# A change to a kernel

A Trainium2 kernel in raw Bass. Each change is traced through the code before it is run; then its result is given, and at the end why.

## The inputs

The reference program's inputs, by name, type and shape:

~~~text
L0_attn_x: float32 [16, 1024, 256]
L0_attn_W_omega: float32 [256, 256]
L0_attn_b_omega: float32 [256]
L0_attn_log_scale: float32 [256]
L0_attn_ln_gamma: float32 [1024]
L0_attn_ln_beta: float32 [1024]
L0_attn_W1: float32 [512, 1024]
L0_attn_b1: float32 [512]
L0_attn_W2: float32 [256, 512]
L0_attn_b2: float32 [256]
L0_ffn_W1: float32 [1024, 256]
L0_ffn_b1: float32 [1024]
L0_ffn_W2: float32 [256, 1024]
L0_ffn_b2: float32 [256]
~~~

## The kernel

This version passes the check below. Parts that the changes do not touch are left out, as marked.

~~~python
from contextlib import ExitStack
import concourse.bass as bass
from concourse import mybir
ALU = mybir.AluOpType
ACT = mybir.ActivationFunctionType
AX = mybir.AxisListType
F32 = mybir.dt.float32
F16 = mybir.dt.float16
BF16 = mybir.dt.bfloat16
U32 = mybir.dt.uint32
ABSMAX = bass.bass_isa.ReduceOp.absmax
P = 128
# ... lines 13 to 20 left out
def phase_mixer_layer(nc, x, w_omega, b_omega, log_scale, ln_gamma, ln_beta, w1, b1, w2, b2,
                      f_w1, f_b1, f_w2, f_b2, pos_table, out):
    BATCH, SEQ, D = x.shape
    E1, C = w1.shape
    F = f_w1.shape[0]
    CH = 512
    NT = CH // P
    CHUNKS = BATCH * SEQ // CH
    KD, KC, KE, KF = D // P, C // P, E1 // P, F // P
    PER_SEQ = SEQ // CH
    assert PER_SEQ == 2 and KD == 2 and C == 4 * D and KE == 4 and KF == 8
    SLOTS = 4
    LAG = 3
# ... lines 34 to 36 left out
    with ctx:
        def sb(name, shape, dt=F32):
            return ctx.enter_context(nc.sbuf_tensor(name, shape, dt))
        def sem(name):
            return ctx.enter_context(nc.semaphore(name))
# ... lines 42 to 46 left out
        wo_hi = sb("wo_hi", [P, KD, D], F16)
        wo_lo = sb("wo_lo", [P, KD, D], F16)
        w1_hi = sb("w1_hi", [P, KC, E1], F16)
        w1_lo = sb("w1_lo", [P, KC, E1], F16)
        w2_hi = sb("w2_hi", [P, KE, D], F16)
        w2_lo = sb("w2_lo", [P, KE, D], F16)
        fw1_t = sb("fw1_t", [P, KD, F], F16)
        fw2_t = sb("fw2_t", [P, KF, D], F16)
# ... lines 55 to 66 left out
        fb1 = sb("fb1", [P, KF])
        relu_bias = sb("relu_bias", [P, KF])
# ... lines 69 to 107 left out
        turned1 = sb("turned1", [P, 2, KD, CH], F16)
# ... lines 109 to 118 left out
        mr_carry = sb("mr_carry", [P, KD, 1])
        mi_carry = sb("mi_carry", [P, KD, 1])
        rr = sb("rr", [P, KD, CH])
        ri = sb("ri", [P, KD, CH])
        qa = sb("qa", [P, KD, CH])
        qb = sb("qb", [P, KD, CH])
        xs = qb[:, :, :].rearrange("p k n -> p (k n)").rearrange("p (t d) -> p t d", d=D)
        sqr = sb("sqr", [P, KD, CH])
        rb = sb("rb", [P, CH])
        q_hi = sqr[:, 1, 0:CH // 2].bitcast(F16)
        q_lo = sqr[:, 1, CH // 2:CH].bitcast(F16)
        ones_h = sb("ones_h", [P, P], F16)
        turned2 = sb("turned2", [P, 2, KD, CH], F16)
# ... lines 132 to 139 stand in the diff
        ch = arena[:, 0:16 * KB].bitcast(F16).rearrange("p (b k n) -> p b k n", b=2, k=KC)
        cl = arena[:, 16 * KB:32 * KB].bitcast(F16).rearrange("p (b k n) -> p b k n", b=2, k=KC)
        z = arena[:, 32 * KB:40 * KB].rearrange("p (k n) -> p k n", k=KE)
        gh = arena[:, 40 * KB:44 * KB].bitcast(F16).rearrange("p (k n) -> p k n", k=KE)
        gl = arena[:, 44 * KB:48 * KB].bitcast(F16).rearrange("p (k n) -> p k n", k=KE)
        rf = arena[:, 48 * KB:56 * KB].rearrange("p (k n) -> p k n", k=SLOTS)
        rh = arena[:, 56 * KB:60 * KB].bitcast(F16).rearrange("p (k n) -> p k n", k=SLOTS)
        rl = arena[:, 60 * KB:64 * KB].bitcast(F16).rearrange("p (k n) -> p k n", k=SLOTS)
        w1_in = arena[:, 32 * KB:48 * KB].rearrange("p (m c) -> p m c", m=KE)
        w1_halves = [arena[:, 8 * KB:16 * KB].rearrange("p (m c) -> p m c", m=KE // 2),
                     x1[:, :, :, :].rearrange("p b t d -> p (b t d)").rearrange("p (m c) -> p m c", m=KE // 2)]
        w1_gamma = [w1_halves[m // 2][:, m % 2] for m in range(KE)]
        gamma_rows = arena[:, 16 * KB:20 * KB]
        beta_rows = arena[:, 20 * KB:24 * KB]
        w_tmp = arena[:, 24 * KB:28 * KB]
        fw2_in = arena[:, 48 * KB:56 * KB].rearrange("p (m f) -> p m f", m=KD)
        fw1_in = arena[:, 56 * KB:64 * KB].rearrange("p (m d) -> p m d", m=KF)
        fw1_signs = x1[:, :, :, :].rearrange("p b t d -> p (b t d)").bitcast(F16)\
            .rearrange("p (s m d) -> p s m d", s=2, m=KF)
        fw2_signs = arena[:, 56 * KB:64 * KB].bitcast(F16).rearrange("p (s m f) -> p s m f", s=2, m=KD)
# ... lines 160 to 162 left out
        ps = ctx.enter_context(nc.psum_tensor("ps", [P, 8, CH], F32))
        ps_rows_a = ps[:, 0:2, :].rearrange("p b (t d) -> p (b t) d", d=D)
# ... lines 165 to 176 left out
        p_fw2 = sem("p_fw2")
# ... lines 178 to 199 left out
        p_tern = sem("p_tern")
# ... lines 201 to 203 left out
        p_plain = sem("p_plain")
# ... lines 205 to 223 left out
        rr_done, ri_done = sem("rr_done"), sem("ri_done")
        ch_done = [sem(f"ch_done{i}") for i in range(4)]
        cl_done = [sem(f"cl_done{i}") for i in range(4)]
# ... lines 227 to 234 left out
        gh_done = [sem(f"gh_done{m}") for m in range(KE)]
        gl_done = [sem(f"gl_done{m}") for m in range(KE)]
        w2_done, x1_done = sem("w2_done"), sem("x1_done")
        bn2_done, mv2_done, ve2_done = sem("bn2_done"), sem("mv2_done"), sem("ve2_done")
        rs2_done, xs2_done = sem("rs2_done"), sem("xs2_done")
        h2_done, l2_done = sem("h2_done"), sem("l2_done")
        turn2_begun, turned2_done = sem("turn2_begun"), sem("turned2_done")
        h1_done, l1_done = sem("h1_done"), sem("l1_done")
        turn1_begun, turned1_done = sem("turn1_begun"), sem("turned1_done")
        f1_done = sem("f1_done")
        relu_done = sem("relu_done")
        rh_done = sem("rh_done")
# ... lines 247 to 252 stand in the diff
                if not isinstance(even, int):
                    for plus in range(7):
                        self.value(1, plus)
                    for plus in (0, 16, 32, 48):
                        self.value(8, plus)
            def value(self, times, plus):
                if isinstance(self.even, int):
                    return times * self.even + plus
                if (times, plus) not in self.held:
                    self.held[times, plus] = self.eng.snap(self.eng.to_reg(self.even * times + plus))
                return self.held[times, plus]
        class Step:
# ... lines 265 to 269 left out
        class Chunk:
            def __init__(self, counts, more):
                self.counts, self.more = counts, more
                self.index = counts.even + more
                self.b = more % 2
            def exists(self):
                return not isinstance(self.index, int) or 0 <= self.index < CHUNKS
# ... lines 277 to 279 left out
        def need(eng, s, c, back=0):
            wait(eng, s, c.counts.value(1, c.more + 1 - back))
        def need_dma(eng, pair, c, back=0):
            wait(eng, pair[c.b], c.counts.value(8, 8 * (c.more - c.b - back) + 16))
        def need_sum(eng, s, c, back=0):
            wait(eng, s, c.counts.value(16, 16 * (c.more + 1 - back)))
        def mixer_rows(c):
            if c.index == 0:
                return ps_rows_first
            return ps_rows_last if c.index == CHUNKS - 1 else ps_rows_b
        def need_turned1(eng, index):
            wait(eng, turned1_done, 16 * NT * (index - 1))
        def need_turned(eng, c, back=0):
            wait(eng, turned2_done, c.counts.value(16 * NT, 16 * NT * (c.more + 1 - back)))
        def need_block(eng, s, m, c, back=0):
            wait(eng, s, c.counts.value(KF, KF * (c.more - back) + m + 1))
# ... lines 296 to 310 left out
        FIRST_SIGNS = 1 + KC + KE // 2
        for k in range(KD):
            for half in range(2):
                groups.append(([(fw1_signs, 4 * half + m, k) for m in range(4)],
                               fw1_t[:, k, 512 * half:512 * half + 512], None, None))
        for k in range(0, KF, 2):
            groups.append(([(fw2_signs, m, k + i) for i in range(2) for m in range(KD)],
                           fw2_t[:, k:k + 2, :].rearrange("p k e -> p (k e)"), None, None))
        SIGN_GROUPS = range(FIRST_SIGNS, len(groups))
        FW1_TURNED = FIRST_SIGNS + 2 * KD
        group_banks = [0] + [(1, 4, 5, 6, 0)[n % 5] for n in range(KC)] + [0, 1]
        group_banks += [n % 2 for n in range(len(SIGN_GROUPS))]
        def group_out(eng, n):
# ... lines 324 to 327 left out
            else:
                eng.wait_ge(p_plain, n - FIRST_SIGNS + 1)
# ... lines 330 to 338 left out
        def _(sp):
# ... lines 340 to 347 left out
            sp.dma_start(fw2_in, f_w2.rearrange("(m p) f -> p m f", p=P)).then_inc(p_fw2, 16)
# ... lines 349 to 351 left out
            def step(s):
                if (c := s.chunk(0)) and c.index < CHUNKS - 1:
                    need(sp, h2_done, c)
                    need(sp, l2_done, c)
                    need_block(sp, f1_done, KF - 1, c, 1)
                    sp.sem_inc(turn2_begun, 1)
                    for j in range(NT):
                        sp.dma_start(turned2[:, :, :, j * P:(j + 1) * P].rearrange("p i k n -> p (i k) n"),
                                     rows2[:, j].rearrange("p i d -> p (i d)"), transpose=True).then_inc(turned2_done, 16)
                if (c := s.chunk(3)) and c.index >= 2:
# ... lines 362 to 368 left out
                if c := s.chunk(4):
                    need(sp, scaled_done, c, 2)
                    sp.dma_start(x_rows[:, c.b], x_v[c.index]).then_inc(x_loaded[c.b], 16)
                if (c := s.chunk(0)) and c.index < CHUNKS - 1:
                    need_dma(sp, x1_biased, c)
                    sp.dma_start(out_v[c.index], x1[:, c.b]).then_inc(stored[c.b], 16)
            run(sp, step, -2)
            last = Chunk(Counts(sp, CHUNKS - 2), 1)
            for half in range(2):
                need(sp, out_done, last, 0 if half == 0 else -1)
                sp.dma_start(out_v[last.index][:, 2 * half:2 * half + 2],
                             x1[:, last.b, 2 * half:2 * half + 2]).then_inc(stored[last.b], 16)
# ... lines 381 to 385 left out
        def _(pool):
# ... lines 387 to 397 left out
            def retrieve(c):
# ... lines 399 to 403 left out
                pool.dma_start(ri[:, :, :], qb[:, :, :], accum_op=ALU.add).then_inc(ri_done, 16)
# ... lines 405 to 410 left out
            def output_sum(c):
                need(pool, out_done, c)
                pool.dma_start(out_v[c.index], x1[:, c.b], accum_op=ALU.add).then_inc(added[c.b], 16)
            def inverse_std_2(c):
                need(pool, ve2_done, c)
                pool.tensor_tensor(rs2[:, :], ve2[:, :], minus_half[:, :], ALU.pow).then_inc(rs2_done, 1)
            def inverse_std_context(c):
                need(pool, cve_done, c)
                need(pool, spread_done, c, 1)
                pool.tensor_tensor(crs[:, :], cve[:, :], minus_half[:, :], ALU.pow).then_inc(crs_done, 1)
            def step(s):
                before, now, nxt, ahead, far = s.chunk(-1), s.chunk(0), s.chunk(1), s.chunk(2), s.chunk(3)
                if nxt and not now:
                    square_lo(nxt, ahead)
                if ahead:
# ... lines 426 to 431 stand in the diff
                    inverse_std_1(far)
                if now:
# ... lines 434 to 447 stand in the diff
                need_sum(pool, q2_done, c)
                need(pool, cl_done[3], c)
                pool.tensor_tensor(sqr[:, 0], sqr[:, 0], sqr[:, 1], ALU.add).then_inc(q_done, 1)
            def square_lo(c, after):
                if after:
                    need(pool, frac_done, after)
                need(pool, q_done, c)
                need(pool, qh_done, c)
                pool.tensor_tensor(q_lo, sqr[:, 0], q_hi, ALU.subtract).then_inc(ql_done, 1)
            def product_imag_sin(c):
                need(pool, mi_done, c)
                need(pool, sin_done, c)
                need(pool, sumr_done, c)
                need_sum(pool, rr_done, c, 1)
                pool.tensor_tensor(qa[:, :, :], mi[:, :, :], sn[:, :, :], ALU.mult).then_inc(qa_done, 1)
            first, second = first_chunks(pool)
# ... lines 464 to 468 left out
            inverse_std_1(second)
# ... lines 470 to 476 left out
        def _(act):
# ... lines 478 to 491 left out
            def normalise_1(c):
                need(act, t1_done, c, 1) if c.index < 3 else need(act, l1_done, c, 3)
                need(act, lean1_done, c)
                if c.index > 1:
                    need_sum(act, ri_done, c, 2)
# ... lines 497 to 500 left out
            def normalise_2(c):
                need(act, h2_done, c, 1)
                need(act, l2_done, c, 1)
                need_turned1(act, min(c.index + 2, CHUNKS - 1))
# ... lines 505 to 509 left out
            def whole_turns(c):
                need(act, y_done, c)
                need_sum(act, q2_done, c, 1)
                act.activation(turn[:, :, :], ph[:, :, :], ACT.Identity, bias=rounder[:, 0:1]).then_inc(turn_done, 1)
            def output(c):
                need_block(act, f2_done, KF - 1, c)
                need(act, xs2_done, c)
                need_dma(act, stored, c)
                act.activation(x1[:, c.b], ps_rows_a, ACT.Copy, scale=down[:, 4:5]).then_inc(out_done, 1)
            def sine(c):
                need(act, frac_done, c)
                need_sum(act, ri_done, c, 1)
# ... lines 522 to 530 left out
            def context_hi(c, part, src):
                need(act, w1_done[KE - 1], c, 2)
                act.copy(ch[:, c.b, 2 * part:2 * part + 2], src).then_inc(ch_done[part], 1)
# ... lines 534 to 538 left out
            def retrieved_real_hi(c):
                need_sum(act, rr_done, c)
                context_hi(c, 2, rr[:, :, :])
            def retrieved_imag_hi(c):
                need_sum(act, ri_done, c)
                context_hi(c, 3, ri[:, :, :])
# ... lines 545 to 571 left out
            def second_hi(c):
                need(act, xs2_done, c)
                need_turned(act, c, 1)
                act.copy(rows2[:, :, 0], xs2[:, :, :]).then_inc(h2_done, 1)
# ... lines 576 to 583 left out
            def relu(c, m):
                need_block(act, f1_done, m, c)
                if m >= SLOTS:
                    need_block(act, rl_done, m - SLOTS, c)
                else:
                    need_block(act, rl_done, m + SLOTS, c, 1)
                act.activation(rf[:, m % SLOTS], ps[:, 4 + m % KE], ACT.Relu, scale=relu_scale[:, 0:1],
                               bias=relu_bias[:, m:m + 1]).then_inc(relu_done, 1)
            def relu_hi(c, m):
                need_block(act, relu_done, m, c)
                if m >= SLOTS:
                    need_block(act, f2_done, m - SLOTS, c)
                else:
                    need_block(act, f2_done, m + SLOTS, c, 1)
                act.copy(rh[:, m % SLOTS], rf[:, m % SLOTS]).then_inc(rh_done, 1)
            def last_mixer(before, now, last):
                sums_hi(last)
                output(before)
# ... lines 602 to 610 left out
                for m in range(KF):
                    if m == KF - 2:
                        normalise_2(last)
                    relu(now, m)
                    relu_hi(now, m)
                act.wait_ge(t1_done, 3)
                need_block(act, f1_done, KF - 1, now)
                act.copy(h2, ps[:, 2:4]).then_inc(h2_done, 1)
            def step(s):
                before, now, nxt, ahead, far = s.chunk(-1), s.chunk(0), s.chunk(1), s.chunk(2), s.chunk(3)
                if now and not ahead:
                    if nxt:
                        last_mixer(before, now, nxt)
                    else:
                        output(before)
                        for m in range(KF):
                            relu(now, m)
                            relu_hi(now, m)
# ... lines 629 to 638 left out
                if before:
                    output(before)
# ... lines 641 to 644 left out
                    normalise_2(now)
                if ahead:
                    cosine(ahead)
                if nxt and not now:
                    for n in W2_GROUPS:
                        group_hi(n)
                    for n in W2_GROUPS:
                        group_lo(n)
                if now:
                    second_hi(now)
                if far:
                    normalise_1(far)
                if ahead:
# ... lines 658 to 673 stand in the diff
                    for n in SIGN_GROUPS[:4]:
# ... lines 675 to 685 stand in the diff
                if now:
                    relu_hi(now, 2)
                    relu(now, 3)
                    relu_hi(now, 3)
                    relu(now, 4)
                if nxt and now:
                    gelu(nxt, 3)
                    gelu_hi(nxt, 3)
                if now:
                    relu(now, 5)
                    relu_hi(now, 4)
                if ahead:
                    square_imag(ahead)
                if now:
                    relu(now, 6)
                if ahead:
                    retrieved_real_hi(ahead)
                if now:
                    relu_hi(now, 5)
                    relu_hi(now, 6)
                if ahead:
                    retrieved_imag_hi(ahead)
# ... lines 708 to 716 stand in the diff
                tiles, hi, lo, scale = groups[n]
                act.wait_ge(p_turned, n + 1)
                if lo is None:
                    act.copy(hi, ps[:, group_banks[n], :]).then_inc(p_plain, 1)
                else:
                    act.activation(hi, ps[:, group_banks[n], :], ACT.Copy,
                                   scale=up[:, scale:scale + 1]).then_inc(p_hi, 1)
            def group_lo(n):
                tiles, hi, lo, scale = groups[n]
                act.wait_ge(p_less, n)
                act.activation(lo, ps[:, group_banks[n], :], ACT.Copy,
                               scale=up[:, scale:scale + 1]).then_inc(p_lo, 1)
            def row_square(m):
# ... lines 730 to 734 left out
            first, second = first_chunks(act)
# ... lines 736 to 738 left out
            group_hi(0)
# ... lines 740 to 751 left out
            for i, (s, w) in enumerate(((p_fw1, fw1_in), (p_fw2, fw2_in))):
# ... lines 753 to 760 left out
            group_hi(1)
# ... lines 762 to 764 left out
            normalise_1(second)
            for n in range(2, 6):
                group_hi(n)
# ... lines 768 to 770 left out
            first_turned(second)
            first_hi(second)
            for n in range(6, 1 + KC):
                group_hi(n)
# ... lines 775 to 784 left out
        def _(pe):
# ... lines 786 to 793 left out
            def omega(c):
                if c.index < 2:
                    need(pe, xh_done, c)
                    need(pe, xl_done, c)
                else:
                    need_turned1(pe, c.index)
# ... lines 800 to 807 left out
            def context_stats(c, after):
                for part in range(4):
                    need(pe, ch_done[part], c)
                    need(pe, cl_done[part], c)
# ... lines 812 to 820 left out
                for j in range(NT):
                    for src in (q_hi, q_lo):
                        last = pe.matmul(ps[:, 3, NT + j:NT + j + 1], src[:, j * P:(j + 1) * P], ones_h[:, 0:1],
                                         start=(src is q_hi), stop=(src is q_lo))
                last.then_inc(stats_done, 1)
            def spread(c):
                need(pe, crs_done, c)
                for j in range(NT):
                    last = pe.transpose(ps[:, 2, j * P:(j + 1) * P], crs[:, j:j + 1].to_broadcast([P, P]), ident[:, :])
                last.then_inc(spread_done, 1)
            def hidden(c, m):
                if c.index == 1:
                    need(pe, z_done[m], c, 1)
                    if m >= 2:
                        need(pe, x1_done, c, 1)
                elif m < 2:
# ... lines 837 to 848 stand in the diff
            def ffn_in(c, m, after):
                if m == 0 and c.index < CHUNKS - 1:
                    need_turned(pe, c)
                elif m == 0:
                    need(pe, h2_done, c)
# ... lines 854 to 860 stand in the diff
                    need(pe, z_done[m], after)
                else:
                    need_block(pe, relu_done, m + KE, c, 1)
                passes = [(a, k) for k in range(KD) for a in (h2, l2)]
                for i, (a, k) in enumerate(passes):
                    last = pe.matmul(ps[:, 4 + m % KE], fw1_t[:, k, m * P:(m + 1) * P], a[:, k],
                                     start=(i == 0), stop=(i == len(passes) - 1))
                last.then_inc(f1_done, 1)
# ... lines 869 to 882 stand in the diff
                    need_block(pe, relu_done, KE + 1, before)
                if not before:
                    pe.wait_ge(p_lo, W2_GROUPS[-1])
                for m in range(KE):
                    need(pe, gh_done[m], c)
                    need(pe, gl_done[m], c)
                if c.index == CHUNKS - 1:
                    need(pe, rbs_done, c)
                    need(pe, csq_done, c)
                rows = mixer_rows(c)
                for j in range(NT):
                    passes = [(a, w, m) for m in range(KE) for a, w in ((gh, w2_hi), (gh, w2_lo), (gl, w2_hi))]
                    for i, (a, w, m) in enumerate(passes):
                        last = pe.matmul(rows[:, j], a[:, m, j * P:(j + 1) * P], w[:, m],
                                         start=(i == 0), stop=(i == len(passes) - 1))
                last.then_inc(w2_done, 1)
# ... lines 899 to 905 left out
            def step(s):
                now, nxt, ahead, far = s.chunk(0), s.chunk(1), s.chunk(2), s.chunk(3)
                if nxt:
                    hidden(nxt, 0)
                    if not now:
                        for n in W2_GROUPS:
                            turn_group(n)
                    hidden(nxt, 1)
                    context_stats(nxt, ahead)
                    if not now:
                        for n in W2_GROUPS:
                            less_hi(n)
                if nxt:
                    hidden(nxt, 2)
# ... lines 920 to 936 stand in the diff
                        ffn_in(now, m, nxt)
                        if nxt and m == KE - 1:
# ... lines 939 to 948 stand in the diff
                        ffn_in(now, m, nxt)
                    if m == 5 and far:
                        omega(far)
                    if now and m >= LAG:
                        ffn_out(now, m - LAG)
                if nxt:
                    mixer_out(nxt, now)
                if now:
                    for m in range(KF - LAG, KF):
                        ffn_out(now, m)
            def bank_free(n):
                used = [i for i in range(n) if group_banks[i] == group_banks[n]]
                if used:
                    group_out(pe, used[-1])
            def turn_group(n):
# ... lines 964 to 971 left out
                for q, (src, m, k) in enumerate(tiles):
                    to, tile = ps[:, group_banks[n], q * P:(q + 1) * P], src[:, m, k * P:(k + 1) * P]
                    if scale in (1, 2):
                        last = pe.matmul(to, tile, ident[:, :], start=(q == 0), stop=False, skip_group_check=True)
# ... lines 976 to 978 left out
            def turn_signs(n):
                tiles = groups[n][0]
                pe.wait_ge(p_tern, 2 if n < FW1_TURNED else 4)
                bank_free(n)
                for q, (src, m, k) in enumerate(tiles):
                    to = ps[:, group_banks[n], q * P:(q + 1) * P]
                    pe.matmul(to, src[:, 0, m, k * P:(k + 1) * P], ident_h, start=True, stop=False)
                    last = pe.matmul(to, src[:, 1, m, k * P:(k + 1) * P], minus_ident_h, start=False, stop=True)
                last.then_inc(p_turned, 1)
            def less_hi(n):
                tiles, hi, lo, scale = groups[n]
                pe.wait_ge(p_hi, n + 1)
                pe.matmul(ps[:, group_banks[n], :], minus_down[:, scale - 1], hi, start=False, stop=True,
                          skip_group_check=True).then_inc(p_less, 1)
# ... lines 993 to 998 left out
            first, second = first_chunks(pe)
# ... lines 1000 to 1010 left out
            first_transposes(second)
# ... lines 1012 to 1021 left out
            omega(second)
# ... lines 1023 to 1025 left out
        def _(dve):
# ... lines 1027 to 1078 left out
            def first_join(c):
                need_turned1(dve, c.index)
# ... lines 1081 to 1083 left out
            def phase_turns(c):
                need(dve, omega_done, c)
                need(dve, abs_done, c, 1)
                need(dve, sin_done, c, 1)
                table = pos_rsqrt[:, c.b * CH:(c.b + 1) * CH]
                for k in range(KD):
                    last = dve.scalar_tensor_tensor(out=ph[:, k], in0=ps[:, 2 + k], scalar=om_bias[:, k:k + 1],
                                                    in1=table, op0=ALU.add, op1=ALU.mult)
                last.then_inc(u_done, 1)
            def phase_sums(c):
                need(dve, u_done, c)
                if c.b:
                    need(dve, ycarry_done, c)
                for k in range(KD):
                    last = dve.tensor_tensor_scan(ph[:, k], ones[:, 0:1].to_broadcast([P, CH]), ph[:, k],
                                                  ph_carry[:, k] if c.b else 0.0, ALU.mult, ALU.add)
                last.then_inc(y_done, 1)
            def carry_phase(c):
                if not c.b:
                    need(dve, y_done, c)
                    dve.tensor_copy(ph_carry[:, :, :], ph[:, :, CH - 1:CH]).then_inc(ycarry_done, 2)
# ... lines 1105 to 1110 left out
            def modulate_real(c):
                need(dve, xf_done, c)
                need(dve, cos_done, c)
                need(dve, ch_done[0], c, 1)
                dve.tensor_tensor(cmr[:, :, :], xf[:, :, :], cs[:, :, :], ALU.mult).then_inc(cmr_done, 1)
            def modulate_imag(c):
                need(dve, xf_done, c)
                need(dve, sin_done, c)
                need(dve, ch_done[1], c, 1)
# ... lines 1120 to 1157 left out
            def product_real_sin(c):
                need(dve, mr_done, c)
                need(dve, sin_done, c)
                need_sum(dve, ri_done, c, 1)
                if c.index:
                    dve.wait_ge(l1_done, min(c.index, CHUNKS - 2))
# ... lines 1164 to 1167 left out
            def retrieve_real_cos(c):
                need(dve, mr_done, c)
                need(dve, ch_done[2], c, 1)
                dve.tensor_tensor(rr[:, :, :], mr[:, :, :], cs[:, :, :], ALU.mult).then_inc(ra_done, 1)
            def retrieve_imag_cos(c):
                need(dve, mi_done, c)
                need(dve, ch_done[3], c, 1)
                dve.tensor_tensor(ri[:, :, :], mi[:, :, :], cs[:, :, :], ALU.mult).then_inc(rb_done, 1)
            def context_lo(c, part, src):
                need(dve, ch_done[part], c)
                need(dve, w1_done[KE - 1], c, 2)
                dve.tensor_tensor(cl[:, c.b, 2 * part:2 * part + 2], src, ch[:, c.b, 2 * part:2 * part + 2],
                                  ALU.subtract).then_inc(cl_done[part], 1)
# ... lines 1181 to 1225 left out
                need(dve, rs2_done, c, 1)
                dve.tensor_scalar(ve2[:, :], mv2[:, :, 1], EPS, LN_SCALE ** -2, ALU.add, ALU.mult)\
                   .then_inc(ve2_done, 1)
            def second_lo(c):
                need(dve, h2_done, c)
                need_turned(dve, c, 1)
                dve.tensor_tensor(rows2[:, :, 1], xs2[:, :, :], rows2[:, :, 0], ALU.subtract).then_inc(l2_done, 1)
            def relu_lo(c, m):
                need_block(dve, rh_done, m, c)
                if m >= SLOTS:
                    need_block(dve, f2_done, m - SLOTS, c)
                else:
                    need_block(dve, f2_done, m + SLOTS, c, 1)
# ... lines 1239 to 1247 stand in the diff
            def last_mixer(now, last):
                lean_2(now)
                second_lo(now)
                context_variance(last)
                for m in range(KE):
                    scale_hidden(last, m)
                for m in range(KE):
                    gelu_lo(last, m)
                for m in range(KF):
                    if m == 3:
                        mixer_residual(last)
                        statistics_2(last)
                        spread_2(last)
                    if m == 5:
                        lean_2(last)
                    relu_lo(now, m)
                need(dve, h2_done, last)
                dve.tensor_tensor(l2, ps[:, 2:4], h2, ALU.subtract).then_inc(l2_done, 1)
            def step(s):
                now, nxt, ahead, far = s.chunk(0), s.chunk(1), s.chunk(2), s.chunk(3)
                if now and not ahead:
                    if nxt:
                        last_mixer(now, nxt)
                    else:
                        for m in range(KF):
                            relu_lo(now, m)
                        output(now)
                    return
                if ahead:
                    fraction(ahead)
                if far:
                    statistics_1(far)
                if now:
                    lean_2(now)
# ... lines 1282 to 1287 stand in the diff
                if far:
                    gains_1(far)
                if ahead:
                    modulate_real(ahead)
                    carry_imag(ahead)
                if nxt:
                    context_variance(nxt)
                if now:
                    second_lo(now)
                if ahead:
                    memory_imag(ahead)
                    sums_real(ahead)
                if far:
                    unit_squares(far)
# ... lines 1302 to 1307 left out
                if far:
                    first_rows_lo(far)
                if ahead:
                    memory_real(ahead)
                    retrieve_imag_cos(ahead)
                if nxt:
                    scale_hidden(nxt, 3)
                if now:
                    relu_lo(now, 0)
                if ahead:
                    retrieve_real_cos(ahead)
                if now:
                    relu_lo(now, 1)
                if ahead:
                    product_real_sin(ahead)
# ... lines 1323 to 1331 stand in the diff
                    gelu_lo(nxt, 0)
                if now:
                    relu_lo(now, 2)
                if far:
                    first_join(far)
                if nxt and now:
                    gelu_lo(nxt, 1)
                if now:
# ... lines 1340 to 1351 stand in the diff
                if now:
                    relu_lo(now, 5)
                    relu_lo(now, 6)
                if ahead:
                    context_lo(ahead, 3, ri[:, :, :])
                if now:
                    relu_lo(now, 7)
                if nxt and not now:
# ... lines 1360 to 1365 stand in the diff
                if nxt:
                    statistics_2(nxt)
                    spread_2(nxt)
            def powers(cols):
                link(dve.tensor_scalar(pw[:, cols], pw[:, cols], 1e-30, None, ALU.max))
                link(dve.tensor_scalar(pw[:, cols].bitcast(U32), pw[:, cols].bitcast(U32), EXPONENT_BITS, None,
                                       ALU.bitwise_and))
                link(dve.reciprocal(up[:, cols], pw[:, cols]))
                link(dve.tensor_scalar(up[:, cols], up[:, cols], 2.0 ** 14, None, ALU.mult))
                return dve.tensor_scalar(down[:, cols], pw[:, cols], 2.0 ** -14, None, ALU.mult)
            def signs(i, w, into):
                flat = w.rearrange("p m d -> p (m d)")
                over, under = (into[:, s].rearrange("p m d -> p (m d)") for s in range(2))
                dve.tensor_scalar(over, flat, thr[:, i:i + 1], None, ALU.is_gt).then_inc(p_tern, 1)
                dve.tensor_scalar(under, flat, neg_thr[:, i:i + 1], None, ALU.is_lt).then_inc(p_tern, 1)
            first, second = first_chunks(dve)
# ... lines 1382 to 1396 left out
            dve.tensor_copy(ident_h, ident[:, :])
            link(dve.tensor_scalar(minus_ident_h, ident[:, :], -1.0, None, ALU.mult))
# ... lines 1399 to 1422 left out
            phase_turns(first)
            dve.wait_ge(p_spread, 2)
            dve.tensor_reduce(mags_all[:, 1:2], ps[:, 7, 0:P], AX.X, ALU.max).then_inc(p_root, 1)
            phase_sums(first)
            carry_phase(first)
# ... lines 1428 to 1431 left out
            statistics_1(second)
# ... lines 1433 to 1443 left out
            gains_1(second)
            unit_squares(second)
# ... lines 1446 to 1448 left out
            sums_real(first)
            carry_imag(first)
            carry_real(first)
            dve.wait_ge(p_tab, 16)
            memory_imag(first)
            memory_real(first)
            need(dve, mi_done, first)
            need(dve, sin_done, first)
            dve.tensor_tensor(qa[:, :, :], mi[:, :, :], sn[:, :, :], ALU.mult).then_inc(qa_done, 1)
            retrieve_real_cos(first)
            retrieve_imag_cos(first)
            product_real_sin(first)
            context_lo(first, 0, cmr[:, :, :])
# ... lines 1462 to 1471 stand in the diff
                                          in1=pw[:, 3:4], op0=ALU.mult, op1=ALU.add))
            link(dve.tensor_scalar(pw[:, 4:5], pw[:, 4:5], float(D), None, ALU.add))
            link(powers(slice(2, 5)))
            dve.tensor_scalar(minus_down[:, 1], ident[:, :], down[:, 2:3], -1.0, ALU.mult, ALU.mult).then_inc(p_diag, 1)
            dve.tensor_tensor(h_down[:, :], down[:, 2:3], down[:, 3:4], ALU.mult)
            dve.tensor_scalar(z_down[:, :], down[:, 1:2], 1.0 / RSTD_SCALE, None, ALU.mult)
            dve.tensor_scalar(relu_scale[:, :], up[:, 4:5], 1.0 / LN_SCALE, None, ALU.mult)
            dve.tensor_scalar(relu_bias[:, :], fb1[:, :], up[:, 4:5], None, ALU.mult).then_inc(p_scales, 1)
            dve.wait_ge(p_mean, 1)
# ... lines 1481 to 1486 stand in the diff
        'L0_attn_ln_beta', 'L0_attn_W1', 'L0_attn_b1', 'L0_attn_W2', 'L0_attn_b2',
        'L0_ffn_W1', 'L0_ffn_b1', 'L0_ffn_W2', 'L0_ffn_b2']
def kernel(**inputs):
    import numpy as np
    import concourse.bacc as bacc
    from concourse.bass_utils import run_bass_kernel_spmd
    nc = bacc.Bacc("TRN2", target_bir_lowering=False, num_devices=1)
    arrays, args = {}, []
    for name in _INS:
        a = np.ascontiguousarray(inputs[name])
        arrays[f"in_{name}"] = a
        args.append(nc.dram_tensor(f"in_{name}", a.shape, mybir.dt.from_np(a.dtype), kind="ExternalInput").ap())
# ... lines 1499 to 1507 left out
~~~

## The check

Each version is built for the chip and then run in the instruction-level simulator with its race detector on. The run must end, and the outputs must be finite and agree with the reference within bounds. A version can fail by a data race, a semaphore race, a deadlock, NaN or inf, wrong values, a read of memory that it has not written, or a refusal by the build. The simulator fills memory that was never written with NaN and refuses most reads of bytes that still belong to an earlier tile. The race detector takes semaphore waits and drains, with what follows from them, as order. Queue order serves between TensorE's matmuls and transposes, except in the row-tile case below; on another engine it does not order a compute instruction's write after an earlier compute instruction's read, whatever the distance. It also counts as data races, when nothing orders them, two engines on one PSUM bank and 32-partition quadrant, reads included; two matmuls from different row tiles of one tiling mode into one bank and quadrant; and two Pool instructions in which different Q7 cores both read or both write the same 16 partitions, the cores being counted from each operand's start partition. A wait on an engine's compute instruction covers its earlier compute instructions. Most reads of SBUF or PSUM bytes last written under another tensor's name are refused, padding included.

## Change 1, to the kernel above

~~~diff
--- before.py
+++ after.py
@@ -132,8 +132,8 @@
         h2, l2 = turned2[:, 0], turned2[:, 1]
         rows1 = xs2[:, :, :].bitcast(F16).rearrange("p t (i d) -> p t i d", i=2)
         rows2 = sb("rows2", [P, NT, 2, D], F16)
-        ident_h = rows2[:, 0, 0, 0:P]
-        minus_ident_h = rows2[:, 0, 0, P:2 * P]
+        signed_idents = sb("signed_idents", [P, 2, P], F16)
+        ident_h, minus_ident_h = signed_idents[:, 0], signed_idents[:, 1]
         minus_down = rows2[:, 0, 1].bitcast(BF16).rearrange("p (i q) -> p i q", q=P)
         KB = 256
         arena = sb("arena", [P, 64 * KB])
@@ -247,6 +247,7 @@
         rl_done = sem("rl_done")
         f2_done = sem("f2_done")
         out_done = sem("out_done")
+        tile_done = sem("tile_done")
         class Counts:
             def __init__(self, eng, even):
                 self.eng, self.even, self.held = eng, even, {}
@@ -426,6 +427,8 @@
                     base_bias(ahead)
                 if now:
                     inverse_std_2(now)
+                if before:
+                    output_sum(before)
                 if nxt and now:
                     square_lo(nxt, ahead)
                 if far:
@@ -434,14 +437,14 @@
                     x1_bias(now)
                 if nxt:
                     inverse_std_context(nxt)
-                if before:
-                    output_sum(before)
                 if ahead:
                     product_imag_sin(ahead)
                     retrieve(ahead)
                 if ahead:
                     square_sums(ahead)
             def square_sums(c):
+                if c.index == 1:
+                    need_sum(pool, ri_done, c)
                 need(pool, sqr_done, c)
                 need(pool, sqi_done, c)
                 pool.dma_start(sqr[:, :, :], turn[:, :, :], accum_op=ALU.add).then_inc(q2_done, 16)
@@ -658,16 +661,28 @@
                     modulated_hi(ahead)
                 if far:
                     first_rows_hi(far)
+                if now and now.index == 0:
+                    for n in SIGN_GROUPS[4:6]:
+                        group_hi(n)
                 if nxt:
                     spread_out(nxt)
                     gelu(nxt, 0)
                     gelu(nxt, 1)
                     gelu(nxt, 2)
+                if now and now.index == 0:
+                    for n in SIGN_GROUPS[6:]:
+                        group_hi(n)
+                    relu(now, 0)
+                    relu_hi(now, 0)
+                if nxt:
                     gelu_hi(nxt, 0)
                     gelu_hi(nxt, 1)
-                if now:
+                if now and now.index > 0:
                     relu(now, 0)
                     relu_hi(now, 0)
+                if now:
+                    relu(now, 1)
+                    relu_hi(now, 1)
                 if nxt:
                     gelu_hi(nxt, 2)
                 if nxt and not now:
@@ -675,11 +690,7 @@
                         group_hi(n)
                     gelu(nxt, 3)
                     gelu_hi(nxt, 3)
-                    for n in SIGN_GROUPS[4:6]:
-                        group_hi(n)
-                if now:
-                    relu(now, 1)
-                    relu_hi(now, 1)
+                if now:
                     relu(now, 2)
                 if ahead:
                     square_real(ahead)
@@ -708,9 +719,6 @@
                 if now:
                     relu(now, 7)
                     relu_hi(now, 7)
-                if nxt and not now:
-                    for n in SIGN_GROUPS[6:]:
-                        group_hi(n)
                 if far:
                     act.activation(idle_sine[:, :], half_pi[:, 0:1], ACT.Sin)
             def group_hi(n):
@@ -837,12 +845,11 @@
                     need(pe, x1_done, c, 1)
                 else:
                     need_block(pe, relu_done, KF - 4 + m, c, 2)
-                if m == 0:
-                    for part in range(4):
-                        need(pe, ch_done[part], c)
-                        need(pe, cl_done[part], c)
                 passes = [(w, a, k) for k in range(KC) for w, a in ((w1_hi, ch), (w1_hi, cl), (w1_lo, ch))]
                 for i, (w, a, k) in enumerate(passes):
+                    if m == 0 and i % (3 * KD) == 0:
+                        need(pe, ch_done[k // KD], c)
+                        need(pe, cl_done[k // KD], c)
                     last = pe.matmul(ps[:, 4 + m], w[:, k, m * P:(m + 1) * P], a[:, c.b, k],
                                      start=(i == 0), stop=(i == len(passes) - 1))
                 last.then_inc(w1_done[m], 1)
@@ -854,7 +861,7 @@
                     need(pe, l2_done, c)
                 if m == 0:
                     if isinstance(c.index, int) and c.index == 0:
-                        pe.wait_ge(p_plain, len(SIGN_GROUPS))
+                        pe.wait_ge(p_plain, 2 * KD)
                 if m >= KE:
                     need_block(pe, relu_done, m - KE, c)
                 elif after:
@@ -869,14 +876,27 @@
             def ffn_out(c, m):
                 if m == 0:
                     need(pe, out_done, c, 1)
+                    if c.index == 0:
+                        pe.wait_ge(p_plain, len(SIGN_GROUPS))
                 need_block(pe, rh_done, m, c)
                 need_block(pe, rl_done, m, c)
                 for j in range(NT):
-                    for a in (rh, rl):
-                        last = pe.matmul(ps_rows_a[:, j], a[:, m % SLOTS, j * P:(j + 1) * P], fw2_t[:, m],
-                                         start=(m == 0 and j % 2 == 0 and a is rh), stop=(m == KF - 1 and a is rl),
-                                         skip_group_check=True)
+                    last = ffn_tile(m, j)
                 last.then_inc(f2_done, 1)
+            def ffn_tile(m, j):
+                for a in (rh, rl):
+                    last = pe.matmul(ps_rows_a[:, j], a[:, m % SLOTS, j * P:(j + 1) * P], fw2_t[:, m],
+                                     start=(m == 0 and j % 2 == 0 and a is rh), stop=(m == KF - 1 and a is rl),
+                                     skip_group_check=True)
+                return last
+            def last_tiles(c):
+                for m in range(KF - 2, KF):
+                    need_block(pe, rh_done, m, c)
+                    need_block(pe, rl_done, m, c)
+                for j in range(NT):
+                    for m in range(KF - 2, KF):
+                        last = ffn_tile(m, j)
+                    last.then_inc(tile_done, 1)
             def mixer_out(c, before):
                 if before and c.index < CHUNKS - 1:
                     need_block(pe, relu_done, KE, before)
@@ -920,17 +940,19 @@
                     if not now:
                         for n in SIGN_GROUPS[:2]:
                             turn_signs(n)
+                    if now and now.index == 0:
+                        for n in SIGN_GROUPS[4:6]:
+                            turn_signs(n)
                     spread(nxt)
                     hidden(nxt, 3)
+                    if now and now.index == 0:
+                        for n in SIGN_GROUPS[6:]:
+                            turn_signs(n)
                     if not now:
                         for n in SIGN_GROUPS[2:4]:
                             turn_signs(n)
+                        mixer_out(nxt, now)
                         omega(far)
-                        for n in SIGN_GROUPS[4:6]:
-                            turn_signs(n)
-                        mixer_out(nxt, now)
-                        for n in SIGN_GROUPS[6:]:
-                            turn_signs(n)
                         return
                 if now and not ahead:
                     for m in range(KF):
@@ -939,10 +961,12 @@
                             mixer_out(nxt, now)
                         if m >= LAG:
                             ffn_out(now, m - LAG)
-                    for m in range(KF - LAG, KF):
+                    for m in range(KF - LAG, KF if nxt else KF - 2):
                         ffn_out(now, m)
                         if nxt and m == KF - 3:
                             last_transposes(nxt)
+                    if not nxt:
+                        last_tiles(now)
                     return
                 for m in range(KF):
                     if now:
@@ -1239,9 +1263,9 @@
                 dve.tensor_tensor(rl[:, m % SLOTS], rf[:, m % SLOTS], rh[:, m % SLOTS], ALU.subtract)\
                    .then_inc(rl_done, 1)
             def output(c):
-                need_block(dve, f2_done, KF - 1, c)
                 need_dma(dve, x1_biased, c)
                 for half in range(2):
+                    dve.wait_ge(tile_done, 2 * half + 2)
                     to = x1[:, c.b, 2 * half:2 * half + 2]
                     dve.scalar_tensor_tensor(out=to, in0=ps_rows_a[:, 2 * half:2 * half + 2], scalar=down[:, 4:5],
                                              in1=to, op0=ALU.mult, op1=ALU.add).then_inc(out_done, 1)
@@ -1282,6 +1306,10 @@
                 if nxt and not now:
                     dve.wait_ge(p_fw1, 16)
                     signs(0, fw1_in, fw1_signs)
+                if now and now.index == 0:
+                    dve.wait_ge(p_fw2, 16)
+                    dve.wait_ge(p_tern, 2)
+                    signs(1, fw2_in, fw2_signs)
                 if ahead:
                     modulate_imag(ahead)
                     sums_imag(ahead)
@@ -1323,9 +1351,6 @@
                 if nxt and not now:
                     for m in range(KE):
                         gelu_lo(nxt, m)
-                    dve.wait_ge(p_fw2, 16)
-                    dve.wait_ge(p_tern, 2)
-                    signs(1, fw2_in, fw2_signs)
                 if ahead:
                     context_lo(ahead, 0, cmr[:, :, :])
                 if nxt and now:
@@ -1340,12 +1365,13 @@
                     relu_lo(now, 3)
                 if nxt and now:
                     gelu_lo(nxt, 2)
+                if now:
+                    relu_lo(now, 4)
+                if nxt and now:
                     gelu_lo(nxt, 3)
-                if now:
-                    relu_lo(now, 4)
                 if ahead:
                     context_lo(ahead, 1, cmi[:, :, :])
-                if far:
+                if far and now:
                     phase_turns(far)
                 if ahead:
                     context_lo(ahead, 2, rr[:, :, :])
@@ -1360,6 +1386,8 @@
                     dve.wait_ge(p_turned, FW1_TURNED)
                 if nxt:
                     mixer_residual(nxt)
+                if far and not now:
+                    phase_turns(far)
                 if far:
                     phase_sums(far)
                     carry_phase(far)
@@ -1462,10 +1490,6 @@
             first_lo(second)
             context_lo(first, 1, cmi[:, :, :])
             context_lo(first, 2, rr[:, :, :])
-            context_lo(first, 3, ri[:, :, :])
-            phase_turns(second)
-            phase_sums(second)
-            carry_phase(second)
             dve.wait_ge(p_spread, 3)
             link(dve.tensor_reduce(pw[:, 2:5], ps[:, 7, 0:3 * P].rearrange("p (i q) -> p i q", q=P), AX.X, ALU.max))
             link(dve.scalar_tensor_tensor(out=pw[:, 3:4], in0=mags_all[:, 1:2], scalar=C ** 0.5,
@@ -1481,6 +1505,10 @@
             link(dve.tensor_scalar(thr[:, :], ps[:, 7, 3 * P:3 * P + 2], 1.0 / (F * D), EPS, ALU.mult, ALU.add))
             link(dve.tensor_scalar(neg_thr[:, :], thr[:, :], -0.5, None, ALU.mult))
             dve.tensor_scalar(thr[:, :], thr[:, :], 0.5, None, ALU.mult).then_inc(p_thr, 1)
+            context_lo(first, 3, ri[:, :, :])
+            phase_turns(second)
+            phase_sums(second)
+            carry_phase(second)
             prepared(dve)
             run(dve, step, -1)
 _INS = ['L0_attn_x', 'L0_attn_W_omega', 'L0_attn_b_omega', 'L0_attn_log_scale', 'L0_attn_ln_gamma',
~~~

### Trace

1. Hunks in order.
- `ident_h`, `minus_ident_h` leave `rows2` for the new tensor `signed_idents` (512 B per partition).
- New semaphore `tile_done`.
- Pool: `output_sum(before)` moves earlier; `square_sums` waits on `ri_done` for chunk 1.
- ACT: sign groups 4 to 7 move from step -1 to step 0; `relu`/`relu_hi` 0 and 1 are re-placed.
- PE `hidden`: the ch/cl waits are split by part.
- PE `ffn_in`/`ffn_out`: `p_plain` thresholds change; `ffn_tile` and `last_tiles` are new.
- PE step: sign turns move to step 0; `mixer_out(0)` goes ahead of `omega(2)`; the last chunk ends in `last_tiles`.
- DVE: `output` waits on `tile_done`; `signs(1)` moves to step 0; `relu_lo(4)` goes before `gelu_lo(3)`; `phase_turns(far)` runs later in step -1; preamble work for `first` and `second` moves behind the `p_thr` increment.

2. Identities. `dve.tensor_copy(ident_h, ident[:, :])` and the -1.0 multiply write both halves of the new tensor. `turn_signs` reads them after `p_tern` 2 or 4, a later DVE increment, which covers both writes. In step 0, `second_hi(0)` overwrites `rows2[:, :, 0]`; the old location would have been destroyed, the new one is not. `minus_down` stays in `rows2[:, 0, 1]`; its last printed use is `less_hi` in step -1, and `mixer_out(0)` waits for `p_lo`. Growth is 512 B; the total cannot be formed because allocation lines are left out.

3. Group numbering. FIRST_SIGNS = 1 + 8 + 2 = 11; FW1_TURNED = 15; sign groups are 11 to 18, on banks 0,1,0,1,0,1,0,1. Step -1 turns groups 11 to 14 and ACT empties them, so `p_plain` = 4. In step 0 group 15 waits for `p_tern` 4 and `p_plain` 3 (bank 0), group 16 for 4 (bank 1), group 17 for 5, and group 18 for 6. ACT supplies 5 and 6 in `SIGN_GROUPS[4:6]` before `spread_out(nxt)`. PE needs nothing from ACT's later gelus to issue `spread(1)` or `hidden(1,3)`, so no loop closes there.

4. Can ACT stick at groups 15 and 16? They need PE past `hidden(1,2)` and `context_stats(1,2)`. ACT's `spread_out(1)` follows at once and already needs that point. `signs(1)` sits on DVE before `context_variance(1)`; ahead of it are `fraction(2)`, `statistics_1(3)` and `lean_2(0)`, none fed by sign groups. The cycle is absent in the printed lines.

5. Arena overlap. `fw2_signs` is 56..64 KB-units, the same as `rh` plus `rl` and as `fw1_in`. `fw2_in` is 48..56, the same as `rf`. `signs(1)` waits for `p_tern` 2, so the reads of `fw1_in` by `signs(0)` are complete. Does `relu(0,0)` write `rf` under the `fw2_in` read? ACT first runs `group_hi` for 17 and 18, waiting for `p_turned` 19, which follows PE's wait for `p_tern` 4. So the reads of `fw2_in` and of `fw2_signs` are both finished. `relu_lo(0,0)` writes `rl` only after `rh_done`, which is later still.

6. FFN start. `ffn_in(0,0)` waits for `p_plain` 4: exactly the four groups filling `fw1_t`. Its bank 4 is ordered by `z_done[0]` of chunk 1. `ffn_out(0,0)` waits for `p_plain` 8, which covers `fw2_t` and ACT's last reads of banks 0 and 1 before PE overwrites them.

7. `hidden` waits. There are 24 passes; `i % 6 == 0` gives i = 0,6,12,18 and k = 0,2,4,6, hence parts 0 to 3. Each part fills two k slices, `2 * part:2 * part + 2`, so every slice is waited on before use. Bank 4 for chunk 1 has `z_done[0]` of chunk 0. For chunk 0, readiness of `w1_hi/w1_lo` and release of bank 4 from group 7 might earlier have been covered by `ch_done[3]`; the PE lines before `run` are left out, so this cannot be settled. The printed lines show no missing order.

8. Step -1 on PE: `mixer_out(0)` now precedes `omega(2)`. It needs gh and gl for all m. ACT's `gelu(0,3)` follows `group_hi` of 11 to 14, which needs turns 13 and 14, issued before `mixer_out`. DVE's four `gelu_lo` come before any wait on omega. DVE then reaches `mixer_residual(0)` with `p_turned` 15 available, then `phase_turns(2)`, where `omega_done` arrives. Had `phase_turns(2)` stayed ahead, it would still only wait on `mixer_out`; the move merely avoids idling.
`phase_sums(2)` still follows `phase_turns(2)`.

9. Steady relu order. `relu(now,1)` before `gelu_hi(nxt,2)` needs `f1_done` 1, which needs `z_done[1]` of nxt, given by `scale_hidden` before any `relu_lo`. `relu_lo(4)` before `gelu_lo(3)` needs `relu_hi(4)`, after `relu(5)`; that needs `rl` 1 and `f1` 5, and `f1` 5 needs `relu` 1. `relu_hi(4)` needs `f2` 0, hence `rl` 0. None needs `gl_done[3]`, since PE's steady `mixer_out` follows the m loop. For index 0 `relu(0)` is issued once, since the other copy has `now.index > 0`. Chunk comparisons of this kind already occur in `normalise_1`.

10. Last chunk. The loop issues `ffn_out` 0 to 4, the range (5, 6) adds 5, and `last_tiles` does 6 and 7, waiting on rh and rl for both. Tiles j = 0,1 lie in bank 0 and j = 2,3 in bank 1. DVE waits for 2 and then 4: only this function increments, four times, in order, so 2 means bank 0 is finished. PE writes bank 1 while DVE reads bank 0, so no bank conflict. Start is only at m = 0. `f2_done` lacks two final increments, but `relu_hi` and `relu_lo` 6 and 7 want only blocks 2 and 3. `sp` waits on `out_done`, still incremented twice.

11. Pool. `output_sum(before)` waits on `out_done`, and ACT's `output` waits on `stored`, so the accumulate follows the base write; the Trainium skill's DMA page requires exactly such a semaphore between accumulate and earlier write. It passes `x1_bias(now)`, which works on the other parity. ACT issues `output(before)` early, with f2 from the previous step. The extra `ri_done` wait comes after `retrieve(1)` has been issued and only adds order.

12. Preamble. `context_lo(first,3)` and `phase_turns(second)` now follow the waits for `p_spread` 3 and `p_mean`. Could those depend on `cl_done[3]` or `u_done`? ACT's magnitude work precedes `normalise_1(second)`, and `first_lo(second)`, needed by `omega(second)`, stays earlier on DVE. PE and Pool details are left out; nothing printed closes a cycle.

13. Weighing: no certain fault appears. The riskiest new access is ACT's `rf`/`rh` write in step 0 over `fw2_in`/`fw2_signs`, closed by `act.wait_ge(p_turned, n + 1)` in `group_hi` for group 18. Residual risk lies in SBUF space, the split ch/cl waits at chunk 0 and the moved preamble. The forecast is a pass.

Verdict before the run: it passes the check (chance of passing: 76 in 100).

### Result

The version passed the check. It also gave the right result on a Trainium2 chip.

## Why change 1 passed

A near version failed with a data race:

~~~text
RaceCondition: Single-core race (core 0)
READ(rows2) without proper synchronization with prior op WRITE(rows2) which is Activation instruction #113, but this READ is only synchronized with Activation instructions through #105.
Prior Instruction I-2001 : ACT TensorCopy wait:S[xs2_done]>=1 out=[dt.float16@rows2_set:[[2048, 128], [512, 4], [1, 256]]] in=[dt.float32@xs2_set:[[1024, 128], [1, 1024]]]  update:S[h2_done]++1
[cut]
~~~

From that version to this one:

~~~diff
--- before.py
+++ after.py
@@ -133,6 +133,6 @@
         rows1 = xs2[:, :, :].bitcast(F16).rearrange("p t (i d) -> p t i d", i=2)
         rows2 = sb("rows2", [P, NT, 2, D], F16)
-        ident_h = rows2[:, 0, 0, 0:P]
-        minus_ident_h = rows2[:, 0, 0, P:2 * P]
+        signed_idents = sb("signed_idents", [P, 2, P], F16)
+        ident_h, minus_ident_h = signed_idents[:, 0], signed_idents[:, 1]
         minus_down = rows2[:, 0, 1].bitcast(BF16).rearrange("p (i q) -> p i q", q=P)
         KB = 256
~~~

The place most easily broken is the source of the identities once sign groups 15 to 18 are turned in step 0. In that step ACT runs `second_hi(0)`, `act.copy(rows2[:, :, 0], xs2[:, :, :])`, while PE's `turn_signs` still reads `ident_h` and `minus_ident_h`. `turn_signs` waits on `p_tern` and on `bank_free`. For groups 15 and 16 `bank_free` asks only for `p_plain` 3 and 4, which ACT gives in step -1, so neither wait orders them with that copy. Groups 17 and 18 wait for `p_plain` 5 and 6, which ACT gives after the copy, so in the old place they would read overwritten identities.

The line that keeps it right is `signed_idents = sb("signed_idents", [P, 2, P], F16)`: nothing printed writes those bytes after the two DVE setup writes, and the later `p_tern` increments cover those for PE.

The near version kept both identities in `rows2[:, 0, 0]`. Its message names the write: ACT TensorCopy with `wait:S[xs2_done]>=1`, output `rows2_set`, update `h2_done`, Activation instruction #113. The reader was ordered only through #105. The reader is cut from the message; it is likely a `turn_signs` matmul of step 0.

In the kernel before the change, all sign groups were turned in step -1, and ACT's `group_hi` for group 18 waited for `p_turned` 19 before `second_hi(0)`. The move removed that protection. The deciding rule, from the check's text and the message, is that cross-engine accesses to the same bytes, at least one of them a write, need semaphore order. The near version on a chip is not run; the overwrite would replace identities with data.

The trace in hindsight. The forecast was right. Step 2 decided it: it named `second_hi(0)` overwriting `rows2[:, :, 0]` in step 0 and the new tensor as the cure, which the near run bears out. The recount agrees: groups 11 to 18, `p_plain` 3 to 6 for the bank waits, 24 passes with parts starting at k = 0, 2, 4, 6, and four `tile_done` increments. Step 13 ranked the `rf`/`rh` access above the identities as riskiest, though the run shows the identities were the live one. Step 11's "works on the other parity" rested on the left-out body of `x1_bias`; steps 7 and 12 rested on left-out PE and Pool lines. The pass settles their doubts on space, the split waits and the moved preamble for the run made.

To carry over. When readers of a constant are moved to a later step, check whether the constant shares bytes with a buffer that another engine first writes in that step, and which wait had kept the old readers ahead of that write.
